# A change to a kernel

A Trainium2 kernel in Tile. Each change is traced through the code before it is run; then its result is given, and at the end why.

## The inputs

From the reference program:

~~~python
kernel_name = 'mk_gnn_preln_d1_gnn_r8_e6f850'
def setup_inputs(seed: int=0):
    np.random.seed(seed)
    _w = jnp.asarray
    def _rec_inputs():
        import jax
        import jax.numpy as jnp
        _gk = jax.random.key(seed)
        x = -0.000202 + 1 * jax.random.normal(jax.random.fold_in(_gk, 1), (12500, 128), jnp.float32)
        _s = jax.random.randint(jax.random.fold_in(_gk, 2), (200000,), 0, 12500, jnp.int32)
        _d = jax.random.randint(jax.random.fold_in(_gk, 3), (200000,), 0, 12500, jnp.int32)
        _loop = jnp.arange(12500, dtype=jnp.int32)
        src = jnp.concatenate([_s, _d, _loop])
        dst = jnp.concatenate([_d, _s, _loop])
        _o = jnp.argsort(dst, stable=True)
        src = src[_o]
        dst = dst[_o]
        edge_attr_20 = -8.62073e-06 + 0.999901 * jax.random.normal(jax.random.fold_in(_gk, 12), (412500, 20), jnp.float32)
        edge_weight = jax.random.uniform(jax.random.fold_in(_gk, 13), (412500,), jnp.float32, 0.0, 0.999999)
        return (x, src, dst, edge_attr_20, edge_weight)
    x, src, dst, edge_attr_20, edge_weight = _rec_inputs()
    def _L0_gnn_setup():
        import jax, jax.numpy as jnp
        import numpy as np
        N_ATOMS = 6250
        N_EDGES = 200000
        N_ATOM_BASIS = 128
        N_RBF = 20
        N_FILTERS = 128
        LOG2 = 0.6931471805599453
        def ssp(x):
            return jax.nn.softplus(x) - LOG2
        key = jax.random.key(seed)
        ks = jax.random.split(key, 16)
        x = jax.random.normal(ks[0], (N_ATOMS, N_ATOM_BASIS), dtype=jnp.float32)
        f_ij = jax.random.normal(ks[1], (N_EDGES, N_RBF), dtype=jnp.float32)
        rcut_ij = jax.random.uniform(ks[2], (N_EDGES,), dtype=jnp.float32)
        idx_i = jnp.sort(jax.random.randint(ks[3], (N_EDGES,), 0, N_ATOMS))
        idx_j = jax.random.randint(ks[4], (N_EDGES,), 0, N_ATOMS)
        s = lambda fi: 1.0 / np.sqrt(fi)
        W_in2f = jax.random.normal(ks[5], (N_ATOM_BASIS, N_FILTERS), dtype=jnp.float32) * s(N_ATOM_BASIS)
        W_f1 = jax.random.normal(ks[6], (N_RBF, N_FILTERS), dtype=jnp.float32) * s(N_RBF)
        b_f1 = jnp.zeros((N_FILTERS,), dtype=jnp.float32)
        W_f2 = jax.random.normal(ks[7], (N_FILTERS, N_FILTERS), dtype=jnp.float32) * s(N_FILTERS)
        b_f2 = jnp.zeros((N_FILTERS,), dtype=jnp.float32)
        W_o1 = jax.random.normal(ks[8], (N_FILTERS, N_ATOM_BASIS), dtype=jnp.float32) * s(N_FILTERS)
        b_o1 = jnp.zeros((N_ATOM_BASIS,), dtype=jnp.float32)
        W_o2 = jax.random.normal(ks[9], (N_ATOM_BASIS, N_ATOM_BASIS), dtype=jnp.float32) * s(N_ATOM_BASIS)
        b_o2 = jnp.zeros((N_ATOM_BASIS,), dtype=jnp.float32)
        return {'x': x, 'f_ij': f_ij, 'rcut_ij': rcut_ij, 'idx_i': idx_i, 'idx_j': idx_j, 'W_in2f': W_in2f, 'W_f1': W_f1, 'b_f1': b_f1, 'W_f2': W_f2, 'b_f2': b_f2, 'W_o1': W_o1, 'b_o1': b_o1, 'W_o2': W_o2, 'b_o2': b_o2}
    _L0_gnn_all = _L0_gnn_setup()
    _L0_gnn_in = {k: v for k, v in _L0_gnn_all.items() if k in ('W_in2f', 'W_f1', 'b_f1', 'W_f2', 'b_f2', 'W_o1', 'b_o1', 'W_o2', 'b_o2')}
    del _L0_gnn_all
    return {'x': x, 'src': src, 'dst': dst, 'edge_attr_20': edge_attr_20, 'edge_weight': edge_weight, 'L0_gnn_W_in2f': _L0_gnn_in['W_in2f'], 'L0_gnn_W_f1': _L0_gnn_in['W_f1'], 'L0_gnn_b_f1': _L0_gnn_in['b_f1'], 'L0_gnn_W_f2': _L0_gnn_in['W_f2'], 'L0_gnn_b_f2': _L0_gnn_in['b_f2'], 'L0_gnn_W_o1': _L0_gnn_in['W_o1'], 'L0_gnn_b_o1': _L0_gnn_in['b_o1'], 'L0_gnn_W_o2': _L0_gnn_in['W_o2'], 'L0_gnn_b_o2': _L0_gnn_in['b_o2']}
~~~

## The kernel

This version passes the check below. Lines that stand in the diff are not repeated here, as marked.

~~~python
from contextlib import ExitStack
# ... lines 2 to 7 stand in the diff
BF16 = mybir.dt.bfloat16
I32 = mybir.dt.int32
AF = mybir.ActivationFunctionType
ALU = mybir.AluOpType
PSUM = bass.MemoryType.PSUM
P = 128
TG = 16
# ... lines 15 to 21 stand in the diff
    return -(-a // b)
@with_exitstack
def gnn_kernel(
    ctx: ExitStack,
    tc: tile.TileContext,
    x: bass.AP,
    src_t: bass.AP,
    dst_t: bass.AP,
    dst_g: bass.AP,
    rcut_t: bass.AP,
    f_t: bass.AP,
    w_in2f: bass.AP,
    w_f1: bass.AP,
    b_f1: bass.AP,
    w_f2: bass.AP,
    b_f2: bass.AP,
    w_o1: bass.AP,
    b_o1: bass.AP,
# ... lines 40 to 45 stand in the diff
    NG, _, RBF, _ = f_t.shape
    NT = NG * TG
    assert D == P and src_t.shape == (P, NT)
    NTILE = ceil_div(N, P)
# ... lines 50 to 55 stand in the diff
    nc.gpsimd.memset(before, 1.0)
    nc.gpsimd.affine_select(out=before, in_=before, compare_op=ALU.is_ge, fill=0.0, base=-1,
                            pattern=[[-1, P]], channel_multiplier=1)
    spare = const.tile([P, 1], F32, name="spare")
    nc.gpsimd.iota(spare, pattern=[[1, 1]], base=N, channel_multiplier=1,
                   allow_small_or_imprecise_dtypes=True)
    half = const.tile([P, 1], F32, name="half")
    nc.vector.memset(half, 0.5)
    eps = const.tile([P, 1], F32, name="eps")
    nc.vector.memset(eps, EPS)
    def load(ap, shape, name):
        t = const.tile(shape, F32, name=name)
        nc.sync.dma_start(t, ap)
        return t
    win = load(w_in2f, [P, P], "win")
    wf2 = load(w_f2, [P, P], "wf2")
    wo1 = load(w_o1, [P, P], "wo1")
    wo2 = load(w_o2, [P, P], "wo2")
    bf1 = load(b_f1[:, None], [P, 1], "bf1")
    bo1 = load(b_o1[:, None], [P, 1], "bo1")
    bf2 = load(b_f2[None, :].to_broadcast([P, P]), [P, P], "bf2")
    bo2 = load(b_o2[None, :].to_broadcast([P, P]), [P, P], "bo2")
    wf1 = const.tile([P, P], F32, name="wf1")
    for j in range(NCHUNK):
        nc.sync.dma_start(wf1[32 * j:32 * j + RBF, :], w_f1)
    def spread(t, n):
        return t[:, None, :].to_broadcast([t.shape[0], n, P])
    prow = const.tile([P, CH], BF16, name="prow")
    nc.gpsimd.iota(prow, pattern=[[0, CH]], base=0, channel_multiplier=1,
# ... lines 85 to 114 stand in the diff
            nc.scalar.dma_start(dg[:n, :], dst_g[g0:g0 + n, :])
            d0 = relp.tile([P, 1], F32, name="d0")
            nc.vector.tensor_copy(d0[:n, :], dg[:n, 0:1])
            rel = relp.tile([P, TG * P], BF16, name="rel")
            nc.vector.tensor_scalar(rel[:n, :], dg[:n, :], d0[:n, :], None, op0=ALU.subtract)
            nc.scalar.dma_start(rel_d[g0:g0 + n, :], rel[:n, :])
# ... lines 121 to 135 stand in the diff
        for c0 in range(0, NTILE, XT):
            n = min(XT, NTILE - c0)
            full = min(n, N // P - c0)
            xb = ln.tile([P, XT, P], F32, name="xb")
            if full < n:
                nc.vector.memset(xb[:, full:n, :], 0.0)
                nc.sync.dma_start(xb[:N % P, full, :], x[(c0 + full) * P:N, :])
            if full:
                nc.sync.dma_start(
                    xb[:, :full, :],
                    x[c0 * P:(c0 + full) * P, :].rearrange("(c p) f -> p c f", p=P),
                )
            st = ln.tile([P, XT, 6], F32, name="st")
            mv = ln.tile([P, XT, 2], F32, name="mv")
            for i in range(n):
                nc.vector.bn_stats(st[:, i, :], xb[:, i, :])
                nc.vector.bn_aggr(mv[:, i, :], st[:, i, :])
            sd = ln.tile([P, XT], F32, name="sd")
            nc.scalar.activation(sd[:, :n], mv[:, :n, 1], AF.Sqrt, bias=eps)
            rs = ln.tile([P, XT], F32, name="rs")
            nc.vector.reciprocal(rs[:, :n], sd[:, :n])
            ve = ln.tile([P, XT], F32, name="ve")
            nc.vector.tensor_scalar(ve[:, :n], mv[:, :n, 1], EPS, -0.5, op0=ALU.add, op1=ALU.mult)
            r2 = ln.tile([P, XT], F32, name="r2")
            nc.vector.tensor_mul(r2[:, :n], rs[:, :n], rs[:, :n])
            nc.vector.tensor_mul(r2[:, :n], r2[:, :n], ve[:, :n])
            nc.vector.scalar_tensor_tensor(rs[:, :n], r2[:, :n], 1.5, rs[:, :n],
                                           op0=ALU.add, op1=ALU.mult)
            hb = ln.tile([P, XT, 3, P], BF16, name="hb")
            for q in range(0, n, QT):
                m = min(QT, n - q)
                xps = ln_ps.tile([P, QT, P], F32, name="xps")
                for i in range(q, q + m):
                    nc.vector.tensor_scalar(xb[:, i, :], xb[:, i, :], mv[:, i, 0:1], rs[:, i:i + 1],
                                            op0=ALU.subtract, op1=ALU.mult)
                    nc.tensor.transpose(xps[:, i - q, :], xb[:, i, :], ident)
                xT = ln.tile([P, QT, P], F32, name="xT")
                nc.scalar.activation(xT[:, :m, :], xps[:, :m, :], AF.Relu)
                hps = ln_ps.tile([P, QT, P], F32, name="hps")
                for i in range(m):
                    nc.tensor.matmul(hps[:, i, :], xT[:, i, :], win, start=True, stop=True)
                nc.scalar.activation(hb[:, q:q + m, 0, :], hps[:, :m, :], AF.Copy)
                left = ln.tile([P, QT, P], F32, name="left")
                nc.vector.tensor_sub(left[:, :m, :], hps[:, :m, :], hb[:, q:q + m, 0, :])
                nc.scalar.activation(hb[:, q:q + m, 1, :], left[:, :m, :], AF.Copy)
                nc.vector.tensor_sub(hb[:, q:q + m, 2, :], left[:, :m, :], hb[:, q:q + m, 1, :])
            nc.sync.dma_start(
                h3[c0 * P:(c0 + n) * P, :].rearrange("(c p) f -> p c f", p=P),
                hb[:, :n, :, :].rearrange("p c k f -> p c (k f)"),
            )
        none = ln.tile([P, 3 * P], BF16, name="none")
        nc.vector.memset(none, 0.0)
        nc.sync.dma_start(h3[NTILE * P:, :], none)
# ... lines 189 to 244 stand in the diff
                nc.sync.dma_start(f[32 * j:32 * j + RBF, :],
                                  f_t[bass.ds(g, 1), j].rearrange("b k n -> k (b n)"))
            ends = []
            for name, t in (("src", src_t), ("dst", dst_t)):
                e = edge.tile([P, TG], I32, name=name)
                nc.sync.dma_start(e, t[:, bass.ds(g * TG, TG)])
                ends.append(e)
            rcut = edge.tile([P, TG], F32, name="rcut")
            nc.sync.dma_start(rcut, rcut_t[:, bass.ds(g * TG, TG)])
            src = edge.tile([P, TG], F32, name="src_f")
            nc.vector.tensor_copy(src, ends[0])
# ... lines 256 to 262 stand in the diff
            softplus_end(a, r)
            count = edge.tile([P, TG], F32, name="count")
            other = edge.tile([P, TG], F32, name="other")
            row = edge.tile([P, TG], I32, name="row")
            for t in range(TG):
                c, i = divmod(t, QT)
                nodes = psum.tile([P, P], F32, name="nodes")
                nc.tensor.transpose(nodes, src[:, t:t + 1].to_broadcast([P, P]), ident)
                same = quad.tile([P, P], F32, name="same")
                nc.vector.tensor_scalar(same, nodes, src[:, t:t + 1], rcut[:, t:t + 1],
                                        op0=ALU.is_equal, op1=ALU.mult)
                mark = quad.tile([P, P], F32, name="mark")
                nc.vector.scalar_tensor_tensor(mark, nodes, src[:, t:t + 1], before,
                                               op0=ALU.is_equal, op1=ALU.mult,
                                               accum_out=count[:, t:t + 1])
                one = slice(t, t + 1)
                nc.vector.tensor_scalar(other[:, one], src[:, one], -1.0, spare,
                                        op0=ALU.mult, op1=ALU.add)
                nc.vector.scalar_tensor_tensor(other[:, one], count[:, one], 0.0, other[:, one],
                                               op0=ALU.is_gt, op1=ALU.mult)
                nc.vector.tensor_add(row[:, one], other[:, one], src[:, one])
                near = quad.tile([P, 3, P], BF16, name="near")
                nc.gpsimd.indirect_dma_start(
                    out=near.rearrange("p k f -> p (k f)"), out_offset=None, in_=h3[:, :],
                    in_offset=bass.IndirectOffsetOnAxis(ap=ends[1][:, one], axis=0))
                v = psum.tile([P, P], F32, name="v")
                nc.tensor.matmul(v, r[:, c, i * P:(i + 1) * P], wf2, start=True, stop=True)
                hg = quad.tile([P, P], F32, name="hg")
                nc.vector.tensor_add(hg, near[:, 1, :], near[:, 2, :])
                nc.vector.tensor_add(hg, hg, near[:, 0, :])
                m = quad.tile([P, P], F32, name="m")
                nc.vector.tensor_add(m, v, bf2)
                nc.vector.tensor_mul(m, m, hg)
                acc = psum.tile([P, P], F32, name="acc")
                nc.tensor.matmul(acc, same, m, start=True, stop=True)
                o = quad.tile([P, P], F32, name="o")
                nc.scalar.activation(o, acc, AF.Copy)
# ... lines 300 to 426 stand in the diff
    import concourse.bacc as bacc
    from concourse.bass_utils import run_bass_kernel_spmd
    x = np.ascontiguousarray(inputs["x"])
    edge_attr = np.asarray(inputs["edge_attr_20"])
# ... lines 431 to 447 stand in the diff
        arrays[name] = np.ascontiguousarray(inputs[f"L0_gnn_{name}"])
    nc = bacc.Bacc("TRN2", target_bir_lowering=False, num_devices=1)
    args = [
        nc.dram_tensor(f"in_{k}", a.shape, mybir.dt.from_np(a.dtype), kind="ExternalInput").ap()
        for k, a in arrays.items()
# ... lines 453 to 458 stand in the diff
~~~

## The check

Each version is built for the chip and then run in the instruction-level simulator with its race detector on. The run must end, and the outputs must be finite and agree with the reference within bounds. A version can fail by a data race, a semaphore race, a deadlock, NaN or inf, wrong values, a read of memory that it has not written, or a refusal by the build. The simulator fills memory that was never written with NaN and refuses most reads of bytes that still belong to an earlier tile. Tile gives a tile its slot at its first write; tiles of one tag take their slots in the order in which the code first writes them, while other ready work may be reordered; a deadlock over slots is found when the kernel is built.

## Change 1, to the kernel above

~~~diff
--- before.py
+++ after.py
@@ -2,6 +2,7 @@
 import concourse.bass as bass
 import concourse.tile as tile
 from concourse import mybir
+from concourse.ap import dram_disjoint_views
 from concourse.masks import make_identity
 from concourse._compat import with_exitstack
 F32 = mybir.dt.float32
@@ -15,7 +16,11 @@
 CH = 512
 NCHUNK = TG * P // CH
 QT = CH // P
-NSUM = 4
+SEGS = (66, 66, 54, 16)
+RW = P + 1
+VIEWS = 16
+ZR = 16
+BIG = float(1 << 20)
 EPS = 1e-5
 XT = 14
 def ceil_div(a, b):
@@ -40,6 +45,7 @@
     w_o2: bass.AP,
     b_o2: bass.AP,
     out: bass.AP,
+    n_edges: int,
 ):
     nc = tc.nc
     N, D = x.shape
@@ -50,6 +56,26 @@
     SUMT = ceil_div(N + P, P)
     parts = next(n for n in range(3, SUMT + 1) if SUMT % n == 0)
     const = ctx.enter_context(tc.tile_pool(name="const", bufs=1))
+    NBLK = NTILE
+    QB = QT * NBLK
+    assert sum(SEGS) == NG
+    NCH = ceil_div(n_edges, CH)
+    class Segment:
+        def __init__(self, k):
+            self.g0 = sum(SEGS[:k])
+            self.c0 = self.g0 * NCHUNK
+            self.c1 = min((self.g0 + SEGS[k]) * NCHUNK, NCH)
+            mean = SEGS[k] * TG * P / QT * P / N
+            spare = QT * TG / 2 * (1 - SEGS[k] / NG)
+            self.cap = ceil_div(mean + spare + 4 * mean ** 0.5, P // QT) * (P // QT)
+            self.cap = int(self.cap)
+            self.T = self.cap * QT // P
+            def low(m):
+                return max(0, int(m - spare / 2 - 5 * m ** 0.5)) // ZR * ZR
+            self.low = low(mean)
+            self.low_last = low(mean * (N % P or P) / P)
+            self.table = tc.dram_tile([QB * self.cap, RW], F32, name=f"slots{k}")
+            self.views = dram_disjoint_views(self.table[:, :], VIEWS)
     ident = const.tile([P, P], F32, name="ident")
     make_identity(nc, ident)
     before = const.tile([P, P], F32, name="before")
@@ -85,30 +111,50 @@
                    allow_small_or_imprecise_dtypes=True)
     ones = const.tile([P, 1], F32, name="ones")
     nc.vector.memset(ones, 1.0)
-    rcut_sb = const.tile([P, NT], F32, name="rcut_sb")
-    nc.scalar.dma_start(rcut_sb, rcut_t)
-    src_f = const.tile([P, NT], F32, name="src_f")
     h3 = tc.dram_tile([(NTILE + 1) * P, 3 * P], BF16, name="h3")
     rel_d = tc.dram_tile([NG, TG * P], BF16, name="rel_d")
     first = const.tile([1, NG], I32, name="first")
     nc.sync.dma_start(first, dst_g[:, 0:1].rearrange("g o -> o g"))
     flag = const.tile([1, 1], I32, name="flag")
-    sums = [tc.dram_tile([SUMT * P, P], F32, name=f"sums{k}") for k in range(NSUM)]
-    with tc.tile_pool(name="prep", bufs=1) as prep:
-        src_i = prep.tile([P, NT], I32, name="src_i")
-        nc.scalar.dma_start(src_i, src_t)
-        nc.vector.tensor_copy(src_f, src_i)
-        zero = prep.tile([P, SUMT // parts * P], F32, name="zero")
-        nc.gpsimd.memset(zero, 0.0)
-        for t in sums:
-            rows = t[:, :].rearrange("(p a c) f -> a p (c f)", p=P, a=parts)
-            for a in range(parts):
-                nc.scalar.dma_start(rows[a], zero)
+    after = const.tile([P, P], BF16, name="after")
+    nc.gpsimd.memset(after, 1.0)
+    nc.gpsimd.affine_select(out=after, in_=after, compare_op=ALU.is_ge, fill=0.0, base=-1,
+                            pattern=[[1, P]], channel_multiplier=-1)
+    nc.vector.scalar_tensor_tensor(after, ident, BIG, after, op0=ALU.mult, op1=ALU.add)
+    less = const.tile([P, P], BF16, name="less")
+    nc.vector.tensor_scalar(less, after, -1.0, None, op0=ALU.mult)
+    ones_b = const.tile([P, P], BF16, name="ones_b")
+    nc.vector.memset(ones_b, 1.0)
+    ones_f = const.tile([P, P], F32, name="ones_f")
+    nc.vector.memset(ones_f, 1.0)
+    blocks = const.tile([P, NBLK], BF16, name="blocks")
+    nc.gpsimd.iota(blocks, pattern=[[1, NBLK]], base=0, channel_multiplier=0,
+                   allow_small_or_imprecise_dtypes=True)
+    places = const.tile([P, P], F32, name="places")
+    nc.gpsimd.iota(places, pattern=[[1, P]], base=0, channel_multiplier=0,
+                   allow_small_or_imprecise_dtypes=True)
+    pcol = const.tile([P, 1], F32, name="pcol")
+    nc.gpsimd.iota(pcol, pattern=[[0, 1]], base=0, channel_multiplier=1,
+                   allow_small_or_imprecise_dtypes=True)
+    bf2_p = const.tile([3, P], BF16, name="bf2_p")
+    left = const.tile([1, P], F32, name="bf2_left")
+    for k in range(3):
+        part = const.tile([1, P], BF16, name=f"bf2_{k}")
+        nc.vector.tensor_copy(part, left if k else bf2[0:1, :])
+        if k < 2:
+            nc.vector.tensor_sub(left, left if k else bf2[0:1, :], part)
+        nc.sync.dma_start(bf2_p[k:k + 1, :], part)
+    zero = const.tile([P, ZR * RW], F32, name="zero")
+    nc.gpsimd.memset(zero, 0.0)
+    bad = const.tile([1, 3 * len(SEGS) + 1], F32, name="bad")
+    nc.vector.memset(bad, 0.0)
+    sums = tc.dram_tile([SUMT * P, P], F32, name="sums")
+    segs = [Segment(k) for k in range(len(SEGS))]
     with tc.tile_pool(name="rel", bufs=2) as relp, tc.tile_pool(
         name="rel_ps", bufs=1, space=PSUM
     ) as rel_ps:
-        bad = relp.tile([P, 4], F32, name="bad", bufs=1)
-        nc.vector.memset(bad, 0.0)
+        out_of = relp.tile([P, 4], F32, name="out_of", bufs=1)
+        nc.vector.memset(out_of, 0.0)
         for k, g0 in enumerate(range(0, NG, P)):
             n = min(P, NG - g0)
             dg = relp.tile([P, TG * P], I32, name="dg")
@@ -121,15 +167,15 @@
             ends = relp.tile([P, 2], F32, name="ends")
             nc.vector.tensor_reduce(ends[:n, 0:1], rel[:n, :], axis=mybir.AxisListType.X, op=ALU.max)
             nc.vector.tensor_reduce(ends[:n, 1:2], rel[:n, :], axis=mybir.AxisListType.X, op=ALU.min)
-            nc.vector.tensor_scalar(bad[:n, 2 * k:2 * k + 1], ends[:n, 0:1], float(P), None,
+            nc.vector.tensor_scalar(out_of[:n, 2 * k:2 * k + 1], ends[:n, 0:1], float(P), None,
                                     op0=ALU.is_ge)
-            nc.vector.tensor_scalar(bad[:n, 2 * k + 1:2 * k + 2], ends[:n, 1:2], 0.0, None,
+            nc.vector.tensor_scalar(out_of[:n, 2 * k + 1:2 * k + 2], ends[:n, 1:2], 0.0, None,
                                     op0=ALU.is_lt)
         worst = relp.tile([P, 1], F32, name="worst", bufs=1)
-        nc.vector.tensor_reduce(worst, bad, axis=mybir.AxisListType.X, op=ALU.max)
+        nc.vector.tensor_reduce(worst, out_of, axis=mybir.AxisListType.X, op=ALU.max)
         nbad = rel_ps.tile([1, 1], F32, name="nbad")
         nc.tensor.matmul(nbad, worst, ones, start=True, stop=True)
-        nc.vector.tensor_copy(flag, nbad)
+        nc.vector.tensor_copy(bad[:, 3 * len(SEGS):], nbad)
     with tc.tile_pool(name="ln", bufs=2) as ln, tc.tile_pool(
         name="ln_ps", bufs=2, space=PSUM
     ) as ln_ps:
@@ -189,56 +235,45 @@
     tc.keep_in_program_order(nc.scalar.preload_act_table_set("natural_log_exp_and_others"))
     def softplus_parts(a, r, z, bias):
         nc.scalar.activation(a, z, AF.Abs, bias=bias)
-        nc.vector.tensor_scalar(r, z, bias, 0.0, op0=ALU.add, op1=ALU.max)
+        nc.scalar.activation(r, z, AF.Relu, bias=bias)
     def softplus_end(a, r):
         nc.scalar.activation(a, a, AF.Exp, scale=-1.0)
         nc.scalar.activation(a, a, AF.Ln, bias=half, scale=0.5)
         nc.vector.tensor_add(r, r, a)
-    def finish(sums, edge, quad, psum):
-        for t0 in range(0, NTILE, QT):
-            n = min(QT, NTILE - t0)
-            n0 = t0 * P
-            full = min(n, N // P - t0)
-            rest = N - n0 - full * P if full < n else 0
-            s = edge.tile([P, len(sums), QT, P], F32, name="s_out", tag="s_out")
-            for k, table in enumerate(sums):
-                nc.sync.dma_start(s[:, k, :n, :],
-                                  table[n0:n0 + n * P, :].rearrange("(c p) f -> p c f", p=P))
-            xo = quad.tile([P, QT, P], F32, name="xo")
-            pieces = []
-            if full:
-                pieces.append((P, slice(0, full), slice(n0, n0 + full * P)))
-            if rest:
-                pieces.append((rest, slice(full, n), slice(n0 + full * P, N)))
-            for p, cs, rows in pieces:
-                nc.scalar.dma_start(xo[:p, cs, :], x[rows, :].rearrange("(c p) f -> p c f", p=p))
-            for k in range(1, len(sums)):
-                nc.vector.tensor_add(s[:, 0, :n, :], s[:, 0, :n, :], s[:, k, :n, :])
-            tps = psum.tile([P, QT, P], F32, name="t_out", tag="nodes")
-            for i in range(n):
-                nc.tensor.transpose(tps[:, i, :], s[:, 0, i, :], ident)
-            sT = quad.tile([P, QT, P], F32, name="sT", tag="m")
-            nc.scalar.activation(sT[:, :n, :], tps[:, :n, :], AF.Copy)
-            z = psum.tile([P, QT, P], F32, name="z_out", tag="z", bufs=1)
-            nc.tensor.matmul(z[:, :n, :], wo1, sT[:, :n, :], start=True, stop=True)
-            a = edge.tile([P, QT, P], F32, name="a_out", tag="a")
-            r = edge.tile([P, QT, P], F32, name="r_out", tag="r")
-            softplus_parts(a[:, :n, :], r[:, :n, :], z[:, :n, :], bo1)
-            softplus_end(a[:, :n, :], r[:, :n, :])
-            v = psum.tile([P, QT, P], F32, name="v_out", tag="v")
-            for i in range(n):
-                nc.tensor.matmul(v[:, i, :], r[:, i, :], wo2, start=True, stop=True)
-            for p, cs, rows in pieces:
-                xi = xo[:p, cs, :]
-                nc.vector.tensor_add(xi, xi, spread(bo2[:p, :], xi.shape[1]))
-                nc.vector.tensor_add(xi, xi, v[:p, cs, :])
-                nc.sync.dma_start(out[rows, :].rearrange("(c p) f -> p c f", p=p), xi)
-    def anyway(sums, edge, quad, psum):
-        zero = edge.tile([P, SUMT // parts * P], F32, name="zero", bufs=1)
-        nc.vector.memset(zero, 0.0)
+    def finish(t0, n, sT, edge, quad, psum):
+        n0 = t0 * P
+        full = min(n, N // P - t0)
+        rest = N - n0 - full * P if full < n else 0
+        xo = quad.tile([P, QT, P], F32, name="xo")
+        pieces = []
+        if full:
+            pieces.append((P, slice(0, full), slice(n0, n0 + full * P)))
+        if rest:
+            pieces.append((rest, slice(full, n), slice(n0 + full * P, N)))
+        for p, cs, rows in pieces:
+            nc.scalar.dma_start(xo[:p, cs, :], x[rows, :].rearrange("(c p) f -> p c f", p=p))
+        z = psum.tile([P, 2, CH], F32, name="z_out", tag="z", bufs=1)[:, 0, :n * P]
+        nc.tensor.matmul(z, wo1, sT, start=True, stop=True)
+        a = edge.tile([P, QT, P], F32, name="a_out", tag="a")
+        r = edge.tile([P, QT, P], F32, name="r_out", tag="r")
+        a_n = a[:, :n, :].rearrange("p c f -> p (c f)")
+        r_n = r[:, :n, :].rearrange("p c f -> p (c f)")
+        softplus_parts(a_n, r_n, z, bo1)
+        softplus_end(a_n, r_n)
+        v = psum.tile([P, QT, P], F32, name="v_out", tag="v")
+        for i in range(n):
+            nc.tensor.matmul(v[:, i, :], r[:, i, :], wo2, start=True, stop=True)
+        for p, cs, rows in pieces:
+            xi = xo[:p, cs, :]
+            nc.vector.tensor_add(xi, xi, spread(bo2[:p, :], xi.shape[1]))
+            nc.vector.tensor_add(xi, xi, v[:p, cs, :])
+            nc.sync.dma_start(out[rows, :].rearrange("(c p) f -> p c f", p=p), xi)
+    def anyway(edge, quad, psum):
+        none = edge.tile([P, SUMT // parts * P], F32, name="none", bufs=1)
+        nc.vector.memset(none, 0.0)
         rows = sums[:, :].rearrange("(p a c) f -> a p (c f)", p=P, a=parts)
         for a in range(parts):
-            nc.sync.dma_start(rows[a], zero)
+            nc.sync.dma_start(rows[a], none)
         with tc.For_i(0, NG, 1) as g:
             f = edge.tile([P, CH], F32, name="f")
             for j in range(NCHUNK):
@@ -256,7 +291,7 @@
             a = edge.tile([P, NCHUNK, CH], F32, name="a")
             r = edge.tile([P, NCHUNK, CH], F32, name="r")
             for c in range(NCHUNK):
-                z = psum.tile([P, CH], F32, name="z", bufs=1)
+                z = psum.tile([P, 2, CH], F32, name="z", bufs=1)[:, 0, :]
                 nc.tensor.matmul(z, wf1[32 * c:32 * c + RBF, :], f[32 * c:32 * c + RBF, :],
                                  start=True, stop=True)
                 softplus_parts(a[:, c, :], r[:, c, :], z, bf1)
@@ -300,127 +335,245 @@
                 nc.gpsimd.indirect_dma_start(
                     out=sums[:, :], out_offset=bass.IndirectOffsetOnAxis(ap=row[:, one], axis=0),
                     in_=o, in_offset=None, compute_op=ALU.add)
-        finish([sums], edge, quad, psum)
+        for t0 in range(0, NTILE, QT):
+            n = min(QT, NTILE - t0)
+            o = quad.tile([P, QT, P], F32, name="s_out")
+            nc.sync.dma_start(o[:, :n, :], sums[t0 * P:(t0 + n) * P, :].rearrange("(c p) f -> p c f", p=P))
+            tps = psum.tile([P, QT, P], F32, name="t_out", tag="nodes")
+            for i in range(n):
+                nc.tensor.transpose(tps[:, i, :], o[:, i, :], ident)
+            sT = quad.tile([P, QT, P], F32, name="sT")
+            nc.scalar.activation(sT[:, :n, :], tps[:, :n, :], AF.Copy)
+            finish(t0, n, sT[:, :n, :].rearrange("p c f -> p (c f)"), edge, quad, psum)
     with tc.tile_pool(name="edge", bufs=2) as edge, tc.tile_pool(
         name="quad", bufs=3
-    ) as quad, tc.tile_pool(name="psum", bufs=2, space=PSUM) as psum:
-        NB = 2 if NG % 2 == 0 else 1
-        loaded = {}
+    ) as quad, tc.tile_pool(name="psum", bufs=2, space=PSUM) as psum, tc.tile_pool(
+        name="state", bufs=1
+    ) as state, tc.tile_pool(name="state_ps", bufs=1, space=PSUM) as state_ps:
+        NB = 2
+        SB = 8
+        kept = {}
+        agg = state.tile([P, NBLK, P], F32, name="agg")
+        free = state_ps.tile([P, CH], F32, name="free")[:, :QB]
+        free_v = free.rearrange("p (t b) -> p t b", b=NBLK)
+        def clear(seg):
+            v = seg.table[:, :].rearrange("(b t c) f -> b t (c f)", t=QT, c=seg.cap)
+            todo = []
+            def put(b, e, low, high):
+                for r in range(low, high, ZR):
+                    n = min(ZR, high - r) * RW
+                    todo.append((v[b:e, :, r * RW:r * RW + n],
+                                 zero[:e - b, None, :n].to_broadcast([e - b, QT, n])))
+            put(0, NBLK, seg.low, seg.cap)
+            put(NBLK - 1, NBLK, seg.low_last, seg.low)
+            return todo
         class Group:
             def __init__(self, g):
-                self.t0 = g * TG
+                self.g = g
+                self.seg = next(s for s in segs if s.g0 * NCHUNK <= g * NCHUNK < s.c1)
+                self.n = min(NCHUNK, NCH - g * NCHUNK)
                 if g % NB == 0:
                     f = edge.tile([P, NB, CH], F32, name="f")
                     for j in range(NCHUNK):
                         nc.sync.dma_start(f[32 * j:32 * j + RBF, :, :],
                                           f_t[g:g + NB, j].rearrange("b k n -> k b n"))
-                    loaded[g // NB] = f
-                self.f = loaded[g // NB][:, g % NB, :]
+                    kept["f"] = f
+                self.f = kept["f"][:, g % NB, :]
                 self.rel = edge.tile([P, TG * P], BF16, name="rel")
                 nc.sync.dma_start(self.rel, rel_d[g:g + 1, :].to_broadcast([P, TG * P]))
                 self.near = edge.tile([P, 3, P], BF16, name="near")
                 with ExitStack() as order:
-                    if "near" in loaded:
-                        order.enter_context(tc.issue_after(loaded["near"]))
+                    if "near" in kept:
+                        order.enter_context(tc.issue_after(kept["near"]))
                     start = nc.sync.value_load(first[0:1, g:g + 1], min_val=0, max_val=N - 1)
-                loaded["near"] = nc.sync.dma_start(self.near.rearrange("p k f -> p (k f)"),
-                                                   h3[bass.ds(start, P), :]).ins
+                kept["near"] = nc.sync.dma_start(self.near.rearrange("p k f -> p (k f)"),
+                                                 h3[bass.ds(start, P), :]).ins
+                if g % SB == 0:
+                    w = min(SB, NG - g) * TG
+                    cols = slice(g * TG, g * TG + w)
+                    src_i = edge.tile([P, SB * TG], I32, name="src_i")
+                    nc.sync.dma_start(src_i[:, :w], src_t[:, cols])
+                    rcut = edge.tile([P, SB * TG], F32, name="rcut")
+                    nc.sync.dma_start(rcut[:, :w], rcut_t[:, cols])
+                    part = edge.tile([P, SB * TG], I32, name="part")
+                    nc.vector.tensor_scalar(part[:, :w], src_i[:, :w], 7, None,
+                                            op0=ALU.logical_shift_right)
+                    blk = edge.tile([P, SB * TG], BF16, name="blk")
+                    nc.vector.tensor_copy(blk[:, :w], part[:, :w])
+                    nc.vector.tensor_scalar(src_i[:, :w], src_i[:, :w], P - 1, None,
+                                            op0=ALU.bitwise_and)
+                    place = edge.tile([P, SB * TG], F32, name="place")
+                    nc.vector.tensor_copy(place[:, :w], src_i[:, :w])
+                    kept["cols"] = rcut, blk, place
+                cols = slice(g % SB * TG, (g % SB + 1) * TG)
+                self.rcut, self.blk, self.place = (t[:, cols] for t in kept["cols"])
                 self.a = edge.tile([P, NCHUNK, CH], F32, name="a")
                 self.r = edge.tile([P, NCHUNK, CH], F32, name="r")
-                self.same = edge.tile([P, TG, P], F32, name="same")
-                self.count = edge.tile([P, TG], F32, name="count")
-                self.row = edge.tile([P, TG], I32, name="row")
-            def pick(self, c):
+                self.inb = edge.tile([P, TG, NBLK], BF16, name="inb")
+                self.top = edge.tile([P, TG], F32, name="top")
+                self.slot = edge.tile([P, TG], I32, name="slot")
+            def hidden(self, c):
+                z = psum.tile([P, 2, CH], F32, name="z", bufs=1)
+                for k in range(2):
+                    rows = slice(32 * (c + k), 32 * (c + k) + RBF)
+                    nc.tensor.matmul(z[:, k, :], wf1[rows, :], self.f[rows, :],
+                                     start=True, stop=True)
+                softplus_parts(self.a[:, c:c + 2, :], self.r[:, c:c + 2, :], z, bf1)
+            def hidden_end(self):
+                softplus_end(self.a[:, :self.n, :], self.r[:, :self.n, :])
+            def rank(self, c):
+                seg = self.seg
+                if c == 0:
+                    nc.vector.tensor_tensor(
+                        self.inb, blocks[:, None, :].to_broadcast([P, TG, NBLK]),
+                        self.blk[:, :, None].to_broadcast([P, TG, NBLK]), op=ALU.is_equal)
+                inb = self.inb[:, c * QT:(c + 1) * QT, :].rearrange("p t b -> p (t b)")
+                if self.g * NCHUNK + c == seg.c0:
+                    begin = state.tile([NBLK, QB], F32, name="begin")
+                    at = state.tile([NBLK, 1], F32, name="begin_at")
+                    for t in range(QT):
+                        nc.vector.tensor_scalar(at, pcol[:NBLK, :], float(QT * seg.cap),
+                                                float(t * seg.cap), op0=ALU.mult, op1=ALU.add)
+                        nc.vector.tensor_scalar(begin[:, t * NBLK:(t + 1) * NBLK],
+                                                ident[:NBLK, :NBLK], at, None, op0=ALU.mult)
+                    nc.tensor.matmul(free, ones_f[:NBLK, :], begin, start=True, stop=False,
+                                     skip_group_check=True)
+                    kept["begin"] = state.tile([1, QB], F32, name="begin_row")
+                    nc.scalar.activation(kept["begin"], free[0:1, :], AF.Copy)
+                else:
+                    self.pass_on()
+                nc.tensor.matmul(free, after, inb, start=False, stop=False, skip_group_check=True)
+                nc.vector.tensor_reduce(self.top[:, c * QT:(c + 1) * QT], free_v,
+                                        axis=mybir.AxisListType.X, op=ALU.max)
+                kept["inb"] = inb
+                if self.g * NCHUNK + c == seg.c1 - 1:
+                    self.pass_on()
+                    self.count()
+                if c == self.n - 1:
+                    nc.vector.tensor_scalar(self.slot, self.top, BIG, float(QB * seg.cap - 1),
+                                            op0=ALU.subtract, op1=ALU.min)
+            def pass_on(self):
+                for m in (less, ones_b):
+                    nc.tensor.matmul(free, m, kept["inb"], start=False, stop=False,
+                                     skip_group_check=True)
+            def count(self):
+                used = state.tile([1, QT, NBLK], F32, name="used")
+                nc.vector.tensor_sub(used.rearrange("p t b -> p (t b)"), free[0:1, :],
+                                     kept["begin"])
+                ext = state.tile([1, 3], F32, name="ext")
+                k = 3 * segs.index(self.seg)
+                X = mybir.AxisListType.XY
+                nc.vector.tensor_reduce(ext[:, 0:1], used, axis=X, op=ALU.max)
+                nc.vector.tensor_reduce(ext[:, 1:2], used[:, :, :NBLK - 1], axis=X, op=ALU.min)
+                nc.vector.tensor_reduce(ext[:, 2:3], used[:, :, NBLK - 1:], axis=X, op=ALU.min)
+                for i, (op, limit) in enumerate(((ALU.is_gt, self.seg.cap),
+                                                 (ALU.is_lt, self.seg.low),
+                                                 (ALU.is_lt, self.seg.low_last))):
+                    nc.vector.tensor_scalar(bad[:, k + i:k + i + 1], ext[:, i:i + 1],
+                                            float(limit), None, op0=op)
+            def message(self, c):
                 at = quad.tile([P, CH], BF16, name="at")
                 nc.vector.tensor_tensor(at, self.rel[:, c * CH:(c + 1) * CH], prow, op=ALU.is_equal)
-                return at
-            def hidden(self, c):
-                z = psum.tile([P, CH], F32, name="z", bufs=1)
-                nc.tensor.matmul(z, wf1[32 * c:32 * c + RBF, :], self.f[32 * c:32 * c + RBF, :],
-                                 start=True, stop=True)
-                softplus_parts(self.a[:, c, :], self.r[:, c, :], z, bf1)
-            def hidden_end(self):
-                softplus_end(self.a, self.r)
-            def compare(self, c):
-                nodes = psum.tile([P, QT, P], F32, name="nodes")
+                picked = psum.tile([P, QT, P], F32, name="picked")
                 for i in range(QT):
-                    t = self.t0 + c * QT + i
-                    nc.tensor.transpose(nodes[:, i, :], src_f[:, t:t + 1].to_broadcast([P, P]), ident)
+                    for k in range(3):
+                        nc.tensor.matmul(picked[:, i, :], at[:, i * P:(i + 1) * P],
+                                         self.near[:, k, :], start=k == 0, stop=k == 2)
+                hg = quad.tile([P, QT, P], F32, name="hg")
                 for i in range(QT):
                     j = c * QT + i
-                    t = self.t0 + j
-                    nc.vector.tensor_scalar(self.same[:, j, :], nodes[:, i, :], src_f[:, t:t + 1],
-                                            rcut_sb[:, t:t + 1], op0=ALU.is_equal, op1=ALU.mult)
-                    mark = quad.tile([P, P], F32, name="mark")
-                    nc.vector.scalar_tensor_tensor(mark, nodes[:, i, :], src_f[:, t:t + 1], before,
-                                                   op0=ALU.is_equal, op1=ALU.mult,
-                                                   accum_out=self.count[:, j:j + 1])
-            def compare_end(self):
-                nodes = src_f[:, self.t0:self.t0 + TG]
-                other = quad.tile([P, TG], F32, name="other")
-                nc.vector.tensor_scalar(other, nodes, -1.0, spare, op0=ALU.mult, op1=ALU.add)
-                nc.vector.scalar_tensor_tensor(other, self.count, 0.0, other,
-                                               op0=ALU.is_gt, op1=ALU.mult)
-                nc.vector.tensor_add(self.row, other, nodes)
-            def message(self, c):
+                    nc.scalar.activation(hg[:, i, :], picked[:, i, :], AF.Copy,
+                                         scale=self.rcut[:, j:j + 1])
                 v = psum.tile([P, QT, P], F32, name="v")
+                nc.tensor.matmul(v.rearrange("p t f -> p (t f)"), ones_b[:3, :], spread(bf2_p, QT),
+                                 start=True, stop=False, skip_group_check=True)
                 for i in range(QT):
                     nc.tensor.matmul(v[:, i, :], self.r[:, c, i * P:(i + 1) * P], wf2,
-                                     start=True, stop=True)
-                at = self.pick(c)
-                hg = psum.tile([P, QT, P], F32, name="hg", bufs=1)
-                for i in range(QT):
-                    for k in range(3):
-                        nc.tensor.matmul(hg[:, i, :], at[:, i * P:(i + 1) * P], self.near[:, k, :],
-                                         start=k == 0, stop=k == 2)
-                m = quad.tile([P, QT, P], F32, name="m")
-                nc.vector.tensor_add(m, v, spread(bf2, QT))
-                nc.vector.tensor_mul(m, m, hg)
-                return m
-            def scatter(self, c, m):
-                acc = psum.tile([P, QT, P], F32, name="acc")
-                for i in range(QT):
-                    nc.tensor.matmul(acc[:, i, :], self.same[:, c * QT + i, :], m[:, i, :],
-                                     start=True, stop=True)
-                o = quad.tile([P, QT, P], F32, name="o", bufs=4)
-                nc.scalar.activation(o, acc, AF.Copy)
+                                     start=False, stop=True, skip_group_check=True)
+                o = quad.tile([P, QT, RW], F32, name="o", bufs=5)
+                nc.vector.tensor_copy(o[:, :, P], self.place[:, c * QT:(c + 1) * QT])
+                nc.vector.tensor_mul(o[:, :, :P], v, hg)
+                views = self.seg.views
                 for i in range(QT):
                     j = c * QT + i
                     nc.gpsimd.indirect_dma_start(
-                        out=sums[j % NSUM][:, :],
-                        out_offset=bass.IndirectOffsetOnAxis(ap=self.row[:, j:j + 1], axis=0),
+                        out=views[j % VIEWS],
+                        out_offset=bass.IndirectOffsetOnAxis(ap=self.slot[:, j:j + 1], axis=0),
                         in_=o[:, i, :],
                         in_offset=None,
-                        compute_op=ALU.add,
                     )
-        def front(group, c):
-            group.compare(c)
-            group.hidden(c)
-            if c == NCHUNK - 1:
-                group.compare_end()
-                group.hidden_end()
-        now = Group(0)
-        for c in range(NCHUNK):
-            front(now, c)
-        for g in range(NG):
-            after = Group(g + 1) if g + 1 < NG else None
-            held = None
-            for c in range(NCHUNK):
-                m = now.message(c)
-                if held is not None:
-                    now.scatter(*held)
-                held = (c, m)
-                if after is not None:
-                    front(after, c)
-            now.scatter(*held)
-            now = after
-        finish(sums, edge, quad, psum)
+        def collect(seg, b):
+            i = b % QT
+            if i == 0:
+                kept["acc"] = psum.tile([P, QT, P], F32, name="acc", bufs=1)
+            acc = kept["acc"]
+            T = seg.T
+            most = max(s.T for s in segs)
+            m = edge.tile([P, most, RW], F32, name="slots", bufs=3)
+            nc.sync.dma_start(m[:, :T, :].rearrange("p t f -> p (t f)"),
+                              seg.table[b * T * P:(b + 1) * T * P, :]
+                              .rearrange("(p t) f -> p (t f)", t=T))
+            to = edge.tile([P, most, P], F32, name="to")
+            nc.vector.tensor_tensor(to[:, :T, :], places[:, None, :].to_broadcast([P, T, P]),
+                                    m[:, :T, P:].to_broadcast([P, T, P]), op=ALU.is_equal)
+            for t in range(T):
+                nc.tensor.matmul(acc[:, i, :], m[:, t, :P], to[:, t, :],
+                                 start=t == 0, stop=t == T - 1)
+            if i == QT - 1 or b == NBLK - 1:
+                b0 = b - i
+                sums_b = agg[:, b0:b + 1, :]
+                if seg is segs[0]:
+                    nc.scalar.activation(sums_b, acc[:, :i + 1, :], AF.Copy)
+                else:
+                    nc.vector.tensor_add(sums_b, sums_b, acc[:, :i + 1, :])
+                if seg is segs[-1]:
+                    finish(b0, i + 1, sums_b.rearrange("p c f -> p (c f)"), edge, quad, psum)
+        groups = {}
+        def front(k):
+            if k >= NCH:
+                return
+            g, c = divmod(k, NCHUNK)
+            if c == 0:
+                groups[g] = Group(g)
+            now = groups[g]
+            now.rank(c)
+            if c % 2 == 0:
+                now.hidden(c)
+            if c == now.n - 1:
+                now.hidden_end()
+        for to, zeros in clear(segs[0]):
+            nc.scalar.dma_start(to, zeros)
+        for k in range(NCHUNK):
+            front(k)
+        for s, seg in enumerate(segs):
+            side = []
+            if s + 1 < len(segs):
+                side += [lambda d=d: nc.sync.dma_start(d[0], d[1]) for d in clear(segs[s + 1])]
+            first_clear = len(side)
+            span = seg.c1 - seg.c0
+            at = {}
+            for i, f in enumerate(side):
+                at.setdefault(seg.c0 + i * (span - 8) // first_clear, []).append(f)
+            if s:
+                for b in range(NBLK):
+                    at.setdefault(seg.c0 + 8 + b * (span - 12) // NBLK, []).append(
+                        lambda b=b: collect(segs[s - 1], b))
+            for k in range(seg.c0, seg.c1):
+                groups[k // NCHUNK].message(k % NCHUNK)
+                front(k + NCHUNK)
+                for f in at.get(k, ()):
+                    f()
+        for b in range(NBLK):
+            collect(segs[-1], b)
+        worst = state.tile([1, 1], F32, name="worst")
+        nc.vector.tensor_reduce(worst, bad, axis=mybir.AxisListType.X, op=ALU.max)
+        nc.vector.tensor_copy(flag, worst)
     missed = nc.values_load(flag[0:1, 0:1], min_val=0, max_val=P)
     with tc.If(missed > 0):
         with tc.tile_pool(name="any_e", bufs=2) as edge, tc.tile_pool(
             name="any_q", bufs=2
         ) as quad, tc.tile_pool(name="any_ps", bufs=2, space=PSUM) as psum:
-            anyway(sums[0], edge, quad, psum)
+            anyway(edge, quad, psum)
 _WEIGHTS = ["W_in2f", "W_f1", "b_f1", "W_f2", "b_f2", "W_o1", "b_o1", "W_o2", "b_o2"]
 def kernel(**inputs):
     import numpy as np
@@ -431,17 +584,20 @@
     n_edges, n_rbf = edge_attr.shape
     size = TG * P
     pad = -n_edges % size
-    def by_partition(a, mode):
-        a = np.pad(np.asarray(a), (0, pad), mode=mode)
+    def padded(a, spread=0):
+        more = np.arange(pad, dtype=a.dtype) * spread % x.shape[0]
+        return np.concatenate([np.asarray(a), more.astype(a.dtype)])
+    def by_partition(a):
         return np.ascontiguousarray(a.reshape(-1, P).T)
+    dst = np.pad(np.asarray(inputs["dst"]), (0, pad), mode="edge")
     f_t = np.pad(edge_attr, ((0, pad), (0, 0)))
     f_t = f_t.reshape(-1, NCHUNK, CH, n_rbf).transpose(0, 1, 3, 2)
     arrays = {
         "x": x,
-        "src_t": by_partition(inputs["src"], "edge"),
-        "dst_t": by_partition(inputs["dst"], "edge"),
-        "dst_g": np.pad(np.asarray(inputs["dst"]), (0, pad), mode="edge").reshape(-1, size),
-        "rcut_t": by_partition(inputs["edge_weight"], "constant"),
+        "src_t": by_partition(padded(inputs["src"], P)),
+        "dst_t": by_partition(dst),
+        "dst_g": dst.reshape(-1, size),
+        "rcut_t": by_partition(padded(inputs["edge_weight"])),
         "f_t": np.ascontiguousarray(f_t),
     }
     for name in _WEIGHTS:
@@ -453,6 +609,6 @@
     ]
     args.append(nc.dram_tensor("out_0", x.shape, F32, kind="ExternalOutput").ap())
     with tile.TileContext(nc) as tc:
-        gnn_kernel(tc, *args)
+        gnn_kernel(tc, *args, n_edges)
     r = run_bass_kernel_spmd(nc, [{f"in_{k}": a for k, a in arrays.items()}], core_ids=[0])
     return r.results[0]["out_0"]
~~~

### Trace

1. The hunks in order.
- Import of `dram_disjoint_views`; `SEGS`, `RW`=129, `VIEWS`=16, `ZR`=16, `BIG`=2^20; new argument `n_edges`.
- `Segment`: one DRAM slot table per segment, `cap`, `T`, `low`, 16 views.
- `const`: `after`, `less`, `ones_b`, `blocks`, `bf2_p`, `zero`, `bad` [1,13]; one `sums`.
- `rel` pool: `bad` renamed `out_of`; `nbad` goes to `bad[:,12:]`.
- `softplus_parts`: Relu on ScalarE. `finish` takes `sT`; tag `z` becomes [P,2,CH].
- `anyway`: its own read-back loop.
- Main block: PSUM `free`, `rank`, `message` with plain scatter, `collect`, `clear`, segment schedule, `flag`.
- - Host: `src` padded with multiples of 128 mod 12500.

2. Sizes. 412500 edges, pad 1196, NG=202=66+66+54+16. NCH=806, NBLK=98, QB=392, N%P=84. Group 201 has n=806−804=2, so `hidden(0)` covers both chunks.
- Segments 0 and 1: mean=346.0, spare=21.5, 4√mean=74.4, total 442, cap=448, T=14, low=240, low_last=128.
- Segment 2: mean 283.1, total 373.9, cap=384, low=176.
- Segment 3: mean 83.9, spare 29.5, total 150, cap=160, low=16, low_last=0.
- - The largest slot is 392·448−1=175615. BIG plus slot stays below 2^24, so fp32 is exact.

3. PSUM banks, main block. `z` takes 2 (bufs=1, `z_out` shares it), `picked` 2, `v` 2 (`v_out` shares it), `acc` 1, `free` 1. The total is 8 of 8. In `anyway`: `z` 2, `nodes` 2, `v` 2, `acc` 2, also 8, and it fits.

4. Do row tiles collide in `z`? `hidden(c)` writes `z[:,0,:]` from partitions 32c.. and `z[:,1,:]` from 32(c+1)... Each half is 512 fp32, so within one call each row tile has its own bank. The Abs and Relu readers are now both on ScalarE and span two banks; Relu belongs to every table set. No collision arises.

5. SBUF per partition, in bytes.
- `edge`: f 8192, rel 8192, near 1536, src_i/rcut/part/place 4096, blk 512, a 16384, r 16384, inb 6272, top/slot 256, slots 3×7224=21672, to 14336: about 97.8K.
- `quad`: at 3072, hg 6144, o 5×2064=10320, xo 6144: about 25.7K.
- `state`: agg 50176, plus about 4.8K.
- - `const`: about 18.6K.
- - The total is near 197K against about 212K usable, outside the 5 KiB margin.

6. Accumulation in `free`. The segment's first matmul has `start=True` and writes all 128 partitions × 392 columns, which sets every bit. It puts b·4·cap+t·cap in column (t,b). Later matmuls have `start=False` and add. `after` is 1 where column>row and BIG on the diagonal, so out[q] gains the count of earlier rows in the same block plus BIG·inb[q]. The max picks the BIG column, and `slot`=base+running count+rank. `pass_on` adds −after·inb, then ones·inb, which leaves the column totals. `count` then reads exact fill levels. The Trainium skill's PSUM page allows a synchronised read in the middle of a group, and Tile orders same-bank accesses between engines. No other tile shares the bank.

7. `inb` lifetime. `rank(0)` of group g+1 writes its own `inb` and then `pass_on` reads group g's. Two are live with bufs=2. Group g−1's last reader was in `rank(0)` of g, so no wait cycle forms. Segment ends fall on c=3 (chunks 263, 527, 743) and c=1 for chunk 805. `self.seg` is fixed per group, so `slot` uses the right cap.

8. Is every table row written before `collect`? Row index is (4b+t)·cap+c in `clear` and in `begin` alike. Rows low..cap are zeroed (in the last block from low_last), and the rows below that must be filled by edges. The host layout puts edge T·128+p at column T, so column t of a chunk holds 128 edges, and the mean per (t,b) is 346.
- Do the self-loops skew this? Segment 0 covers about 4096 dst nodes, blocks 0–31. Those blocks gain 32 per t, and the others lose about 10, giving means 367 and 336 with σ≈18–19. The cap 448 sits 4.2σ above, and low 240 sits 5σ below.
- Segment 2: 275+32=307 against 384 is 4.4σ; 275 against 176 is 6σ.
- Segment 3 has 14·4+6=62 chunks, so 7936 edges per t: mean 81, about 79+32=111 in own blocks against 160; 79 against 16.
- Pad edges inside chunk 805 number 806·512−412500=172, with src i·128 mod 12500 spread over blocks and weight 0.
- An overflow has roughly one chance in several hundred and would set `bad`, handing the work to `anyway`. An underflow, which would read NaN rows, is rarer still.

9. Zero rows have place 0 and message 0, so `to` routes zeros to node 0 harmlessly. `collect` reads T·P=4·cap rows per block. `acc[:,i,:]` = mᵀ·to is [feature,node], which is the `sT` layout that `finish` needs. The four groups in `acc` run one after another. A later `start=True` clears bits only, and no earlier column group accumulates again. Nodes 84..127 of block 97 receive zero and are not stored.

10. Ordering on the tables. Zero DMAs write `seg.table`, scatters write `views[j % 16]`, and `collect` reads `seg.table`. Do the views keep an edge to the parent table? The Trainium skill says, on DMA: Bandwidth & Descriptors, that DMAs are ordered only by completion semaphores, so these edges are needed. The body of `dram_disjoint_views` is not among the printed lines. In program order the clears for segment s+1 end by chunk c0+span−8, and collects start at c0+8 of the next segment, yet program order alone is no guarantee. Scatters in different views carry distinct slots by step 6, so their bytes do not overlap. The zero DMAs use a broadcast source, which is allowed, and disjoint destinations.

11. `message`. `v` starts with a K=3 matmul, `start=True`, over all 512 columns, then four adds. The moving operand `spread(bf2_p, QT)` has a zero step along the free dimension only, with partitions from dim 0. `tensor_mul(o, v, hg)` has one PSUM input, since `hg` is now SBUF. `o[:, :, P]` is written by the copy, so all 129 columns are defined. `rcut` multiplies `hg` as a per-partition scale, giving the same product as the old `same`.

12. Shared tags. `a_out` and `r_out` share `a` and `r` (bufs=2), but in the main block `finish` runs only in the final collects, after all messages. `rcut/blk/place` are renewed at g%8==0 while the older set is still read one group behind: two live, bufs=2. `acc` (bufs=1) stays open over four collects, and nothing else uses that tag. `begin_row` is read by `count` before the next segment rewrites it. The shift and mask are int32 to int32.

13. `bad`: memset first, columns 0–11 from `count`, column 12 from `nbad`. `worst` ≤ 128 fits `max_val=P`, and `flag` is written before `values_load`.

14. Weighing. No certain fault was found in banks, space, accumulation bits, slots or fill levels. The riskiest new access is the scatter through `views[j % VIEWS]` against the clears and collects on `seg.table`. Overlap between scatters is closed by the unique `slot` from `rank`, while the edge to the parent table rests on unprinted helper code. A race there ranks first among possible faults, and a build refusal of a new operand form ranks second. The forecast is a pass.

Verdict before the run: it passes the check (chance of passing: 62 in 100).

### Result

The version read memory that it had not written, or went out of bounds.

~~~text
RuntimeError: Attempt to read data for sbuf tensor top_49903 (id: 4808) accessed memory that's potentially conflicting with
  - top_49197 (line 413, id: 4732)
~~~

## Trying a fix

The message names a read of `top_49903`, the tile being read, that touches bytes of `top_49197`, an earlier tile of the same tag; line 413 stands beside the earlier one. In `rank`, each chunk writes four columns of `self.top`, and at `c == self.n - 1` the new `tensor_scalar` reads all `TG` = 16. With NCH = 806, group 201 has n = 806 - 804 = 2, so only columns 0 to 7 are written. Columns 8 to 15 still belong to the tile that held the slot before. Step 2 counts n = 2 but does not carry it to this line. The read and the write of `self.slot` must stop at `self.n * QT` columns. Filling `top` first would add work for slots that no `message` uses. `hidden_end` already stops at `self.n`, and `inb` is written whole.

~~~diff
--- before.py
+++ after.py
@@ -451,5 +451,7 @@
                     self.count()
                 if c == self.n - 1:
-                    nc.vector.tensor_scalar(self.slot, self.top, BIG, float(QB * seg.cap - 1),
+                    w = self.n * QT
+                    nc.vector.tensor_scalar(self.slot[:, :w], self.top[:, :w], BIG,
+                                            float(QB * seg.cap - 1),
                                             op0=ALU.subtract, op1=ALU.min)
             def pass_on(self):
~~~

For group 201 the read now covers columns 0 to 7, which its two `tensor_reduce` calls wrote; the other groups keep all 16. `message` runs for chunks 804 and 805 only, so it reads the same eight columns of `slot`. No space or count changes. What remains is whatever the stop hid: the final collects, the fill limits and the ordering of `views` against `seg.table`. These weigh less, since the fault lay in the last group. Chance of passing: 85 in 100.

The patched version passed the check.

The run confirms that the unwritten columns of `top` were what stopped the check. The patch cures the fault: the read of foreign bytes is gone, no order is added, and no overlap or part of the change is given up. Clearing `self.top` where `Group` makes it would be another place to mend. The patched version was not run on a chip.

## Why change 1 failed

The rule comes from the check: most reads of bytes that still belong to an earlier tile are refused, this `tensor_scalar`'s among them, so such a read may cover only what its own tile has had written. Before the change `front` ran all `NCHUNK` chunks of each group, and `compare_end` read `self.count` only after the last one.

By the code only the checker objects: the stale values reach `slot` columns that no scatter reads (not run on a chip).

The trace in hindsight. Step 2 found the short group and tested one user of it: "Group 201 has n=806−804=2, so `hidden(0)` covers both chunks." It did not carry n=2 to the other per-group tiles of width `TG`. Step 7 reached the line and closed on the cap alone: "`self.seg` is fixed per group, so `slot` uses the right cap." It left open whether `self.top` was fully written by then.

Step 14 then reported that "No certain fault was found" and forecast a pass, although the unsliced read of `self.top` stood in the printed lines, with `:self.n` in `hidden_end` as a model. The helper-ordering risk that step 14 ranked first stands unchanged in the patched version and did not fail the check.

To carry over. When a change makes the last group shorter than the rest (a count like `self.n`), list every per-group tile that is written in per-chunk slices. Check that each later read of the whole tile is cut to the columns that the short group wrote, or that the remaining columns are written before that read.
